# Moving a thirteenth embedding table from row gathers to the one-hot matmul path, with the unit split, step order and gather pacing adjusted

A Trainium2 kernel in raw Bass, reviewed for correctness before it was run.

## The reference

~~~python
import numpy as np
import jax
import jax.numpy as jnp
def _softmax(x, axis=-1):
    return jax.nn.softmax(x, axis=axis)
def _gelu(x):
    return jax.nn.gelu(x, approximate=True)
def _silu(x):
    return jax.nn.silu(x)
def _sigmoid(x):
    return jax.nn.sigmoid(x)
def _layernorm(x, axis=-1, eps=1e-05):
    m = jnp.mean(x, axis=axis, keepdims=True)
    v = jnp.var(x, axis=axis, keepdims=True)
    return (x - m) / jnp.sqrt(v + eps)
def _scatter_add(tgt, idx, src, axis=0):
    return tgt.at[idx].add(src)
def _segment_sum(src, seg, n):
    return jax.ops.segment_sum(src, seg, n)
kernel_name = 'mk_dlrm_tower_d1_rec_r8_637d7f'
def setup_inputs(seed: int=0):
    np.random.seed(seed)
    _w = jnp.asarray
    def _rec_inputs():
        import jax
        import jax.numpy as jnp
        _tk = jax.random.key(seed)
        dense_ctx = jax.random.normal(jax.random.fold_in(_tk, 190), (512, 16), jnp.float32)
        ids = jnp.stack([jax.random.randint(jax.random.fold_in(_tk, 200 + f), (512,), 0, v, jnp.int32) for f, v in enumerate([1250, 1000, 1000, 1250, 12500, 12500, 1250, 125000, 1000, 12500, 1250, 1250, 1000, 1250, 12500, 1000, 12500, 1000, 1000, 1250, 1250, 12500, 1000, 1000, 1250, 1000, 12500])], axis=1)
        tbl_0 = 0.05 * jax.random.normal(jax.random.fold_in(_tk, 500 + 0), (1250, 128), jnp.float32)
        tbl_1 = 0.05 * jax.random.normal(jax.random.fold_in(_tk, 500 + 1), (1000, 128), jnp.float32)
        tbl_2 = 0.05 * jax.random.normal(jax.random.fold_in(_tk, 500 + 2), (1000, 128), jnp.float32)
        tbl_3 = 0.05 * jax.random.normal(jax.random.fold_in(_tk, 500 + 3), (1250, 128), jnp.float32)
        tbl_4 = 0.05 * jax.random.normal(jax.random.fold_in(_tk, 500 + 4), (12500, 128), jnp.float32)
        tbl_5 = 0.05 * jax.random.normal(jax.random.fold_in(_tk, 500 + 5), (12500, 128), jnp.float32)
        tbl_6 = 0.05 * jax.random.normal(jax.random.fold_in(_tk, 500 + 6), (1250, 128), jnp.float32)
        tbl_7 = 0.05 * jax.random.normal(jax.random.fold_in(_tk, 500 + 7), (125000, 128), jnp.float32)
        tbl_8 = 0.05 * jax.random.normal(jax.random.fold_in(_tk, 500 + 8), (1000, 128), jnp.float32)
        tbl_9 = 0.05 * jax.random.normal(jax.random.fold_in(_tk, 500 + 9), (12500, 128), jnp.float32)
        tbl_10 = 0.05 * jax.random.normal(jax.random.fold_in(_tk, 500 + 10), (1250, 128), jnp.float32)
        tbl_11 = 0.05 * jax.random.normal(jax.random.fold_in(_tk, 500 + 11), (1250, 128), jnp.float32)
        tbl_12 = 0.05 * jax.random.normal(jax.random.fold_in(_tk, 500 + 12), (1000, 128), jnp.float32)
        tbl_13 = 0.05 * jax.random.normal(jax.random.fold_in(_tk, 500 + 13), (1250, 128), jnp.float32)
        tbl_14 = 0.05 * jax.random.normal(jax.random.fold_in(_tk, 500 + 14), (12500, 128), jnp.float32)
        tbl_15 = 0.05 * jax.random.normal(jax.random.fold_in(_tk, 500 + 15), (1000, 128), jnp.float32)
        tbl_16 = 0.05 * jax.random.normal(jax.random.fold_in(_tk, 500 + 16), (12500, 128), jnp.float32)
        tbl_17 = 0.05 * jax.random.normal(jax.random.fold_in(_tk, 500 + 17), (1000, 128), jnp.float32)
        tbl_18 = 0.05 * jax.random.normal(jax.random.fold_in(_tk, 500 + 18), (1000, 128), jnp.float32)
        tbl_19 = 0.05 * jax.random.normal(jax.random.fold_in(_tk, 500 + 19), (1250, 128), jnp.float32)
        tbl_20 = 0.05 * jax.random.normal(jax.random.fold_in(_tk, 500 + 20), (1250, 128), jnp.float32)
        tbl_21 = 0.05 * jax.random.normal(jax.random.fold_in(_tk, 500 + 21), (12500, 128), jnp.float32)
        tbl_22 = 0.05 * jax.random.normal(jax.random.fold_in(_tk, 500 + 22), (1000, 128), jnp.float32)
        tbl_23 = 0.05 * jax.random.normal(jax.random.fold_in(_tk, 500 + 23), (1000, 128), jnp.float32)
        tbl_24 = 0.05 * jax.random.normal(jax.random.fold_in(_tk, 500 + 24), (1250, 128), jnp.float32)
        tbl_25 = 0.05 * jax.random.normal(jax.random.fold_in(_tk, 500 + 25), (1000, 128), jnp.float32)
        tbl_26 = 0.05 * jax.random.normal(jax.random.fold_in(_tk, 500 + 26), (12500, 128), jnp.float32)
        _rk = jax.random.fold_in(_tk, 7)
        W_top1 = 0.0521996 * jax.random.normal(jax.random.fold_in(_tk, 801), (367, 512), jnp.float32)
        W_top2 = 0.0441942 * jax.random.normal(jax.random.fold_in(_tk, 802), (512, 256), jnp.float32)
        W_top3 = 0.0625 * jax.random.normal(jax.random.fold_in(_tk, 803), (256, 1), jnp.float32)
        b_top1 = jnp.zeros((512,), jnp.float32)
        b_top2 = jnp.zeros((256,), jnp.float32)
        return (dense_ctx, ids, tbl_0, tbl_1, tbl_2, tbl_3, tbl_4, tbl_5, tbl_6, tbl_7, tbl_8, tbl_9, tbl_10, tbl_11, tbl_12, tbl_13, tbl_14, tbl_15, tbl_16, tbl_17, tbl_18, tbl_19, tbl_20, tbl_21, tbl_22, tbl_23, tbl_24, tbl_25, tbl_26, W_top1, b_top1, W_top2, b_top2, W_top3)
    dense_ctx, ids, tbl_0, tbl_1, tbl_2, tbl_3, tbl_4, tbl_5, tbl_6, tbl_7, tbl_8, tbl_9, tbl_10, tbl_11, tbl_12, tbl_13, tbl_14, tbl_15, tbl_16, tbl_17, tbl_18, tbl_19, tbl_20, tbl_21, tbl_22, tbl_23, tbl_24, tbl_25, tbl_26, W_top1, b_top1, W_top2, b_top2, W_top3 = _rec_inputs()
    def _L0_rec_setup():
        import jax, jax.numpy as jnp
        import numpy as np
        key = jax.random.key(seed)
        B, F, D = (2048, 27, 128)
        inputs = jax.random.normal(key, (B, F, D), dtype=jnp.float32)
        return {'inputs': inputs, 'num_feas': F}
    _L0_rec_all = _L0_rec_setup()
    _L0_rec_in = {k: v for k, v in _L0_rec_all.items() if k in ()}
    del _L0_rec_all
    return {'dense_ctx': dense_ctx, 'ids': ids, 'tbl_0': tbl_0, 'tbl_1': tbl_1, 'tbl_2': tbl_2, 'tbl_3': tbl_3, 'tbl_4': tbl_4, 'tbl_5': tbl_5, 'tbl_6': tbl_6, 'tbl_7': tbl_7, 'tbl_8': tbl_8, 'tbl_9': tbl_9, 'tbl_10': tbl_10, 'tbl_11': tbl_11, 'tbl_12': tbl_12, 'tbl_13': tbl_13, 'tbl_14': tbl_14, 'tbl_15': tbl_15, 'tbl_16': tbl_16, 'tbl_17': tbl_17, 'tbl_18': tbl_18, 'tbl_19': tbl_19, 'tbl_20': tbl_20, 'tbl_21': tbl_21, 'tbl_22': tbl_22, 'tbl_23': tbl_23, 'tbl_24': tbl_24, 'tbl_25': tbl_25, 'tbl_26': tbl_26, 'W_top1': W_top1, 'b_top1': b_top1, 'W_top2': W_top2, 'b_top2': b_top2, 'W_top3': W_top3}
def reference(dense_ctx, ids, tbl_0, tbl_1, tbl_2, tbl_3, tbl_4, tbl_5, tbl_6, tbl_7, tbl_8, tbl_9, tbl_10, tbl_11, tbl_12, tbl_13, tbl_14, tbl_15, tbl_16, tbl_17, tbl_18, tbl_19, tbl_20, tbl_21, tbl_22, tbl_23, tbl_24, tbl_25, tbl_26, W_top1, b_top1, W_top2, b_top2, W_top3):
    import jax
    import jax.numpy as jnp
    def _L0_rec_ref(inputs, num_feas):
        import jax, jax.numpy as jnp
        import numpy as np
        dot_products = jnp.einsum('bnd,bmd->bnm', inputs, inputs)
        r, c = np.tril_indices(num_feas, k=-1)
        flat_interactions = dot_products[:, c, r]
        return flat_interactions
    e = jnp.stack([tbl_0[ids[:, 0]], tbl_1[ids[:, 1]], tbl_2[ids[:, 2]], tbl_3[ids[:, 3]], tbl_4[ids[:, 4]], tbl_5[ids[:, 5]], tbl_6[ids[:, 6]], tbl_7[ids[:, 7]], tbl_8[ids[:, 8]], tbl_9[ids[:, 9]], tbl_10[ids[:, 10]], tbl_11[ids[:, 11]], tbl_12[ids[:, 12]], tbl_13[ids[:, 13]], tbl_14[ids[:, 14]], tbl_15[ids[:, 15]], tbl_16[ids[:, 16]], tbl_17[ids[:, 17]], tbl_18[ids[:, 18]], tbl_19[ids[:, 19]], tbl_20[ids[:, 20]], tbl_21[ids[:, 21]], tbl_22[ids[:, 22]], tbl_23[ids[:, 23]], tbl_24[ids[:, 24]], tbl_25[ids[:, 25]], tbl_26[ids[:, 26]]], axis=1)
    z = _L0_rec_ref(e, 27)
    z = z.reshape(z.shape[0], -1)
    h = jnp.concatenate([z, dense_ctx], axis=1)
    h = jnp.maximum(h @ W_top1 + b_top1, 0.0)
    h = jnp.maximum(h @ W_top2 + b_top2, 0.0)
    y = h @ W_top3
    return y
_drawn_inputs = setup_inputs
def setup_inputs(seed=0):
    import zlib
    import numpy as np
    out = dict(_drawn_inputs(seed))
    spreads = {'b_top1': (0.0, 0.1), 'b_top2': (0.0, 0.1)}
    factors = {}
    for name, (base, spread) in spreads.items():
        noise = np.random.default_rng([zlib.crc32(name.encode()), seed]).standard_normal(out[name].shape)
        drawn = base * np.exp(spread * noise) if base else spread * noise
        out[name] = jnp.asarray(drawn.astype(out[name].dtype))
    for name, factor in factors.items():
        out[name] = (out[name] * factor).astype(out[name].dtype)
    return out
~~~

## The kernel before

This version passed the check below.

~~~python
from contextlib import ExitStack
import concourse.bass as bass
from concourse import mybir
F32 = mybir.dt.float32
F32R = mybir.dt.float32r
I32 = mybir.dt.int32
ALU = mybir.AluOpType
ACT = mybir.ActivationFunctionType
B, F, D = 512, 27, 128
DENSE, H1, H2 = 16, 512, 256
P = 128
STRIP = 32
BANK = 512
M1, M2 = H1 // P, H2 // P
TILES = [(b, P) for b in range(0, B, P)]
TP = 125
TP_EVEN = TP // 16 * 16
FOUND = [(1, 0, 8), (2, 0, 8), (8, 0, 8), (12, 0, 8), (15, 0, 8), (17, 0, 8), (18, 0, 8), (22, 0, 8), (23, 0,
         8), (25, 0, 8), (0, 128, 10), (3, 128, 10)]
JOBS = [(s0, B - s0) for _, s0, _ in FOUND]
CHUNKS = [c for _, _, c in FOUND]
MOST = max(CHUNKS)
NEEDED = [len([1 for s0, _ in JOBS if s0 <= b0]) for b0, _ in TILES]
MARK_SIZE = 1024
def chunks(n):
    return 1 << (MARK_SIZE // n).bit_length() - 1
UNITS = [(j, c, c + chunks(n)) for j, (_, n) in enumerate(JOBS) for c in range(0, CHUNKS[j], chunks(n))]
def units_of(j):
    return [u for u in UNITS if u[0] == j]
HALF = [units_of(j)[(len(units_of(j)) + 1) // 2][1] for j in range(len(JOBS))]
def chunks_in(j, h):
    return (0, HALF[j]) if h == 0 else (HALF[j], CHUNKS[j])
def units_in(j, h):
    return [u for u in units_of(j) if (u[1] >= HALF[j]) == bool(h)]
BY_ACT = [u for u in UNITS if u[0] >= 1 and u[2] == CHUNKS[u[0]]]
BY_DVE = [u for u in UNITS if u not in BY_ACT]
MB = 8
MARK_BUFS, RAW_BUFS, SPLIT_BUFS, ROW_BUFS = MB, 3, 3, 2
IDS_BANKS, AWAY_BUFS = 3, 2
def through(units, j):
    return len([u for u in units if u[0] <= j])
def lows(j):
    return 2 * j + 1
PLACES = [f for f in range(F) if f not in [x for x, _, _ in FOUND]] + [f for f, _, _ in FOUND[::-1]]
def place_of(j):
    return F - 1 - j
N_GATHERED = [F - n for n in NEEDED]
SLOTS = max(N_GATHERED)
AT_ID = [sum(N_GATHERED[:i]) for i in range(len(TILES))]
PER_BANK = BANK // P
F_PITCH = -(-F // PER_BANK) * PER_BANK
GROUPS = [[range(g, min(g + PER_BANK, ng)) for g in range(0, ng, PER_BANK)] for ng in N_GATHERED]
RING_BANKS = 3
K_STEPS = (F - 1) // 2
PAIRS = F * K_STEPS
BLOCKS = -(-(PAIRS + DENSE) // P)
PAIRS_IN = [min(P, PAIRS - c * P) for c in range(BLOCKS)]
K_IN = [min(P, PAIRS + DENSE - c * P) for c in range(BLOCKS)]
DENSE_AT = PAIRS_IN[-1]
EARLY = P // K_STEPS + 1
MIDDLE = 2 * P // K_STEPS + 1
WARM_FIRST = 5
WARM_SECOND = 0
GRAM_PARTS = 4
ORDER = """
find 0 0, find 0 1, find 1 0, find 1 1, turn 0 0, find 2 0, find 2 1, find 3 0, find 3 1, find 4 0
turn 0 1, find 4 1, turn 0 2, find 5 0, turn 0 3, find 5 1, turn 0 4, find 6 0, find 6 1, find 7 0
find 7 1, turn 1 0, find 8 0, find 8 1, find 9 0, turn 1 1, find 9 1, find 10 0, turn 1 2, turn 1 3
find 10 1, gram 0 0, gram 0 1, gram 0 2, gram 0 3, find 11 0, find 11 1, turn 2 0, pairs 0 0
pairs 0 1, pairs 0 2, turn 2 1, gram 1 0, gram 1 1, gram 1 2, gram 1 3, l1 0 0, l1 0 1, l1 0 2
l1 0 3, l1 0 4, pairs 1 0, pairs 1 1, pairs 1 2, turn 2 2, l2 0 0, l2 0 1, l1 1 0, l1 1 1, l1 1 2
turn 2 3, l1 1 3, l1 1 4, l3 0, gram 2 0, gram 2 1, gram 2 2, gram 2 3, l2 1 0, l2 1 1, turn 3 0
l3 1, pairs 2 0, pairs 2 1, pairs 2 2, l1 2 0, l1 2 1, l1 2 2, turn 3 1, l1 2 3, l1 2 4, turn 3 2
turn 3 3, gram 3 0, gram 3 1, gram 3 2, gram 3 3, l2 2 0, l2 2 1, pairs 3 0, pairs 3 1, pairs 3 2
l3 2, l1 3 0, l1 3 1, l1 3 2, l1 3 3, l1 3 4, l2 3 0, l2 3 1, l3 3
"""
def steps():
    words = [w.split() for w in ORDER.replace("\n", ",").split(",") if w.strip()]
    return [(kind, *(int(n) for n in at)) for kind, *at in words]
STEPS = steps()
PACE = """
8 marks_used 1, 10 marks_used 3, 12 marks_used 6, 14 marks_used 8, 16 marks_used 10, 18 marks_used 13
20 marks_used 15, 22 marks_used 18, 24 marks_used 20, 26 turned 4, 28 marks_used 25, 30 marks_used 27
32 marks_used 30, 34 turned 6, 36 marks_used 35, 38 products 1, 42 products 2
"""
def paces():
    rows = [w.split() for w in PACE.replace("\n", ",").split(",") if w.strip()]
    return {int(gather): (of, int(value)) for gather, of, value in rows}
def takes(step):
    kind, i, *part = step
    if kind == "find":
        return [(kind, i)] if part[0] == 0 else []
    if kind in ("l1", "l2"):
        return [(kind, i, m) for m in range(M1 if kind == "l1" else M2)] if part[0] == 0 else []
    return [] if kind == "gram" else [step]
RING = [use for s in STEPS for use in takes(s)]
MOVED = [s for s in STEPS if s[0] == "turn" or s[0] == "find" and s[2] == 1]
TURNS = [s for s in STEPS if s[0] == "turn"]
def in_ring(moved):
    return RING.index(moved[:2] if moved[0] == "find" else moved)
LAST_OF = [max(e for e, s in enumerate(MOVED)
               if (s[1] <= i if s[0] == "turn" else JOBS[s[1]][0] <= TILES[i][0])) for i in range(len(TILES))]
FIRST_RING = max(in_ring(s) for s in MOVED[:LAST_OF[0] + 1]) + 1
LAST_OF[0] = max(e for e, s in enumerate(MOVED) if in_ring(s) < FIRST_RING)
LATE_RING = len([use for s in STEPS[:STEPS.index(("find", len(JOBS) - 1, 1))] for use in takes(s)])
def ring_at(use):
    e = RING.index(use)
    if e >= LATE_RING:
        at = (e - LATE_RING) % (IDS_BANKS + RING_BANKS)
        return RING_BANKS + 2 + at if at < IDS_BANKS else at - IDS_BANKS
    return e % (RING_BANKS + 2 if e < FIRST_RING else RING_BANKS)
def marks_order():
    made, used, before = 0, 0, []
    for s in STEPS:
        n = min(len(UNITS), used + MARK_BUFS)
        before.append(UNITS[made:n])
        made = max(made, n)
        if s[0] == "find":
            used += len(units_in(s[1], s[2]))
    return before
def build(nc, ids, found_ids, tables, w1, w2, small, denseT, out):
    ctx = ExitStack()
    with ctx:
        def sb(name, shape, dt=F32):
            return ctx.enter_context(nc.sbuf_tensor(name, shape, dt))
        def pb(name, shape):
            return ctx.enter_context(nc.psum_tensor(name, shape, F32))
        def sem(name):
            return ctx.enter_context(nc.semaphore(name))
        ids_sb = sb("ids_sb", [P, sum(N_GATHERED)], I32)
        rows = sb("rows", [P, ROW_BUFS, SLOTS, D])
        rowsT = sb("rowsT", [P, B, F_PITCH])
        rowsT_f = rowsT[:, :, :].rearrange("p b f -> p f b")
        raw = sb("raw", [TP, RAW_BUFS, MOST * D])
        high = sb("high", [TP, SPLIT_BUFS, MOST * D], F32R)
        low = sb("low", [TP, SPLIT_BUFS, MOST * D], F32R)
        fids = sb("fids", [len(FOUND), B], I32)
        fids_r = sb("fids_r", [P, B], F32R)
        pick = sb("pick", [P, len(FOUND), P], F32R)
        row_no_i = {c: sb(f"row_no_i{c}", [P, c], I32) for c in sorted(set(CHUNKS))}
        row_no = {c: sb(f"row_no{c}", [P, c]) for c in sorted(set(CHUNKS))}
        away = sb("away", [TP, AWAY_BUFS, MARK_SIZE])
        marks = sb("marks", [TP, MARK_BUFS, MARK_SIZE], F32R)
        gram = sb("gram", [P, F + K_STEPS, STRIP])
        pairs = sb("pairs", [P, F, K_STEPS])
        pairs_flat = pairs[:, :, :].rearrange("p a k -> p (a k)")
        zT = sb("zT", [P, BLOCKS, B])
        w1_sb = sb("w1_sb", [P, BLOCKS, H1])
        w2_sb = sb("w2_sb", [P, M1, H2])
        small_sb = sb("small_sb", [P, M1 + M2 + M2])
        b1_sb, b2_sb, w3_sb = small_sb[:, 0:M1], small_sb[:, M1:M1 + M2], small_sb[:, M1 + M2:]
        h1T = sb("h1T", [P, M1, P])
        h2T = sb("h2T", [P, M2, P])
        y_sb = sb("y_sb", [1, B])
        ident = sb("ident", [P, P])
        still = sb("still", [P, P])
        ring = pb("ring", [P, RING_BANKS, BANK])
        ids_ps = pb("ids_ps", [P, IDS_BANKS, BANK])
        gram_ps = pb("gram_ps", [P, STRIP, STRIP])
        ids_in = sem("ids_in")
        fids_in = sem("fids_in")
        first_half_in = [sem(f"first_half_in{h}") for h in range(2)]
        raw_in = [sem(f"raw_in{r}") for r in range(RAW_BUFS)]
        w1_in = sem("w1_in")
        w2_in = sem("w2_in")
        small_in = sem("small_in")
        dense_in = sem("dense_in")
        still_ready = sem("still_ready")
        ident_zero = sem("ident_zero")
        ident_ready = sem("ident_ready")
        row_no_made = sem("row_no_made")
        row_no_ready = sem("row_no_ready")
        gram_cleared = sem("gram_cleared")
        pick_ready = sem("pick_ready")
        fids_cleared = sem("fids_cleared")
        fids_ready = sem("fids_ready")
        row_in = [[sem(f"row_in{r}_{s}") for s in range(SLOTS)] for r in range(ROW_BUFS)]
        high_ready = sem("high_ready")
        low_ready = sem("low_ready")
        spread = sem("spread")
        first_marked = sem("first_marked")
        marked = sem("marked")
        marked_too = sem("marked_too")
        away_ready = sem("away_ready")
        marks_used = sem("marks_used")
        turned = sem("turned")
        taken = sem("taken")
        products = sem("products")
        gram_part = sem("gram_part")
        regrouped = sem("regrouped")
        repeated = sem("repeated")
        early_ready = sem("early_ready")
        middle_ready = sem("middle_ready")
        late_ready = sem("late_ready")
        paired = sem("paired")
        z_ready = sem("z_ready")
        z_ready_too = sem("z_ready_too")
        l1_done = sem("l1_done")
        h1_ready = sem("h1_ready")
        l2_done = sem("l2_done")
        h2_ready = sem("h2_ready")
        h2_ready_too = sem("h2_ready_too")
        l3_done = sem("l3_done")
        y_ready = sem("y_ready")
        out_done = sem("out_done")
        def ring_bank(use):
            at = ring_at(use)
            if at < RING_BANKS:
                return ring[:, at, :]
            if at >= RING_BANKS + 2:
                return ids_ps[:, at - RING_BANKS - 2, :]
            at = (at - RING_BANKS) * STRIP // 2
            return gram_ps[:, at:at + STRIP // 2, :].rearrange("p g j -> p (g j)")
        def mark_of(unit, c):
            n = JOBS[unit[0]][1]
            return marks[:, UNITS.index(unit) % MARK_BUFS, (c - unit[1]) * n:(c - unit[1] + 1) * n]
        def marks_of(unit):
            j, c0, c1 = unit
            return marks[:, UNITS.index(unit) % MARK_BUFS, 0:(c1 - c0) * JOBS[j][1]].rearrange(
                "p (c b) -> p c b", c=c1 - c0)
        def window(n, a0, a1):
            flat = gram[0:n, :, :].rearrange("p j i -> p (j i)")
            start = flat[:, (a0 + 1) * STRIP + a0:]
            return bass.AP(start.tensor, start.offset,
                           [list(start.ap[0]), [STRIP + 1, a1 - a0], [STRIP, K_STEPS]])
        block = ctx.enter_context(nc.Block())
        @block.sync
        def _(sp):
            sp.dma_start(ids_sb[:, :], ids).then_inc(ids_in, 16)
            for k, (f, _, c) in enumerate(FOUND):
                if k >= RAW_BUFS:
                    sp.wait_ge(low_ready, lows(k - RAW_BUFS))
                    if k == RAW_BUFS:
                        sp.wait_ge(marks_used, len(units_in(0, 0)))
                whole = tables[f].rearrange("(p r) d -> p (r d)", r=c)
                if k == 0:
                    for h in range(2):
                        d0, d1 = (x * D for x in chunks_in(k, h))
                        for p0, p1 in ((0, TP_EVEN), (TP_EVEN, TP)):
                            sp.dma_start(raw[p0:p1, k, d0:d1], whole[p0:p1, d0:d1]).then_inc(first_half_in[h], 16)
                else:
                    for p0, p1 in ((0, TP_EVEN), (TP_EVEN, TP)):
                        sp.dma_start(raw[p0:p1, k % RAW_BUFS, 0:c * D],
                                     whole[p0:p1, :]).then_inc(raw_in[k % RAW_BUFS], 16)
                if k == 1:
                    sp.dma_start(small_sb[:, :], small).then_inc(small_in, 16)
                if k == 4:
                    sp.dma_start(zT[DENSE_AT:DENSE_AT + DENSE, BLOCKS - 1, :], denseT).then_inc(dense_in, 16)
                if 4 <= k < 4 + BLOCKS:
                    c = k - 4
                    whole_16 = K_IN[c] // 16 * 16
                    for p0, p1 in ((0, whole_16), (whole_16, K_IN[c])):
                        if p1 > p0:
                            sp.dma_start(w1_sb[p0:p1, c, :], w1[c * P + p0:c * P + p1, :]).then_inc(w1_in, 16)
                if k == 4 + BLOCKS:
                    sp.dma_start(w2_sb[:, :, :], w2.rearrange("(m p) n -> p m n", p=P)).then_inc(w2_in, 16)
            sp.wait_ge(y_ready, len(TILES))
            sp.dma_start(out, y_sb[:, :]).then_inc(out_done, 16)
            sp.wait_ge(out_done, 16)
        @block.gpsimd
        def _(pool):
            nc.gpsimd.memset(still[:, :], 0.0).then_inc(still_ready, 1)
            nc.gpsimd.memset(ident[:, :], 0.0).then_inc(ident_zero, 1)
            pool.wait_ge(ident_zero, 1)
            nc.gpsimd.affine_select(out=ident[:, :], in_=ident[:, :], compare_op=ALU.not_equal, fill=1.0,
                                    base=0, pattern=[[-1, P]], channel_multiplier=1).then_inc(ident_ready, 1)
            for c in row_no_i:
                nc.gpsimd.iota(row_no_i[c][:, :], pattern=[[1, c]], base=0,
                               channel_multiplier=c).then_inc(row_no_made, 1)
            for i, (_, n) in enumerate(TILES):
                if i == 0:
                    pool.wait_ge(ids_in, 16)
                for s in range(N_GATHERED[i]):
                    if i >= ROW_BUFS and s % PER_BANK == 0:
                        pool.wait_ge(turned, TURNS.index(("turn", i - ROW_BUFS, s // PER_BANK)) + 1)
                    of, value = paces().get(AT_ID[i] + s, ("", 0))
                    if of == "marks_used":
                        pool.wait_ge(marks_used, value)
                    if of == "turned":
                        pool.wait_ge(turned, value)
                    if of == "l1_done":
                        pool.wait_ge(l1_done, value)
                    if of == "paired":
                        pool.wait_ge(paired, value)
                    if of == "gram_part":
                        pool.wait_ge(gram_part, value)
                    if of == "products":
                        pool.wait_ge(products, value)
                    nc.gpsimd.indirect_dma_start(
                        out=rows[0:n, i % ROW_BUFS, s, :], out_offset=None, in_=tables[PLACES[s]],
                        in_offset=bass.IndirectOffsetOnAxis(ap=ids_sb[0:n, AT_ID[i] + s:AT_ID[i] + s + 1], axis=0),
                    ).then_inc(row_in[i % ROW_BUFS][s], 16)
        @block.tensor
        def _(pe):
            def use_ring(use):
                at = RING.index(use)
                held = [x for x in RING[:at] if ring_at(x) == ring_at(use)]
                if held:
                    kind, i, *part = held[-1]
                    if kind == "pairs":
                        wait_z(i, part[0])
                    elif kind == "l1":
                        pe.wait_ge(h1_ready, M1 * i + part[0] + 1)
                    elif kind == "l2":
                        wait_h2(i, part[0])
                    elif kind == "l3":
                        pe.wait_ge(y_ready, i + 1)
                    else:
                        pe.wait_ge(taken, MOVED.index(("find", i, 1) if kind == "find" else held[-1]) + 1)
                return ring_bank(use)
            def wait_z(i, c):
                if c == 1:
                    pe.wait_ge(z_ready_too, i + 1)
                else:
                    pe.wait_ge(z_ready, 2 * i + c // 2 + 1)
            def wait_h2(i, m):
                pe.wait_ge(h2_ready_too if m else h2_ready, i + 1)
            def spread_ids(j):
                b0, n = JOBS[j]
                if j >= IDS_BANKS:
                    pe.wait_ge(marked, through(BY_DVE, j - IDS_BANKS))
                if j - IDS_BANKS >= 1:
                    pe.wait_ge(away_ready, j - IDS_BANKS)
                if j == IDS_BANKS:
                    pe.wait_ge(pick_ready, 2)
                nc.tensor.matmul(ids_ps[:, j % IDS_BANKS, 0:n], pick[:, j, :], fids_r[:, b0:b0 + n],
                                 start=True, stop=True).then_inc(spread, 1)
            def warm(times, bank):
                for _ in range(times):
                    nc.tensor.matmul(bank[:, 0:P], still[:, :], still[:, :], start=True, stop=True)
            pe.wait_ge(still_ready, 1)
            warm(WARM_FIRST, ring[:, 0, :])
            pe.wait_ge(fids_ready, 1)
            pe.wait_ge(pick_ready, 1)
            for j in range(IDS_BANKS):
                spread_ids(j)
            warm(WARM_SECOND, ring[:, 0, :])
            pe.wait_ge(ident_ready, 1)
            pe.wait_ge(gram_cleared, 1)
            for step in STEPS:
                kind, i = step[:2]
                if kind == "find":
                    _, n = JOBS[i]
                    half = step[2]
                    bank = use_ring(("find", i)) if half == 0 else ring_bank(("find", i))
                    if (i, half) == (0, 0):
                        pe.wait_ge(first_half_in[0], 32)
                    else:
                        pe.wait_ge(low_ready, lows(i) - 1 + half)
                    for unit in units_in(i, half):
                        _, c0, c1 = unit
                        if c1 == CHUNKS[i] and i + IDS_BANKS < len(JOBS):
                            spread_ids(i + IDS_BANKS)
                        if unit in BY_ACT:
                            pe.wait_ge(marked_too, BY_ACT.index(unit) + 1)
                        elif unit == UNITS[0]:
                            pe.wait_ge(first_marked, 1)
                        else:
                            pe.wait_ge(marked, BY_DVE.index(unit) + 1)
                        for c in range(c0, c1):
                            if unit == UNITS[0] and c == c0 + 1:
                                pe.wait_ge(marked, 1)
                            if (i, half) == (0, 0):
                                last = nc.tensor.matmul(bank[:, 0:n], raw[:, 0, c * D:(c + 1) * D],
                                                        mark_of(unit, c).bitcast(F32), start=c == 0, stop=False)
                                continue
                            for part in (high, low):
                                last = nc.tensor.matmul(
                                    bank[:, 0:n], part[:, i % SPLIT_BUFS, c * D:(c + 1) * D], mark_of(unit, c),
                                    start=c == 0 and part is high, stop=c == CHUNKS[i] - 1 and part is low)
                        last.then_inc(marks_used, 1)
                elif kind == "turn":
                    n = TILES[i][1]
                    bank = use_ring(step)
                    for m, s in enumerate(GROUPS[i][step[2]]):
                        pe.wait_ge(row_in[i % ROW_BUFS][s], 16 * (i // ROW_BUFS + 1))
                        last = nc.tensor.transpose(bank[:, m * n:(m + 1) * n],
                                                   rows[0:n, i % ROW_BUFS, s, :], ident[0:n, 0:n])
                    last.then_inc(turned, 1)
                elif kind == "gram":
                    b0, n = TILES[i]
                    part = step[2]
                    if part == 0:
                        pe.wait_ge(taken, LAST_OF[i] + 1)
                        if i >= 1:
                            pe.wait_ge(regrouped, 2 * i)
                    for g in range(part * STRIP // GRAM_PARTS, (part + 1) * STRIP // GRAM_PARTS):
                        for s in range(n // STRIP):
                            places = rowsT[:, b0 + s * STRIP + g, 0:F]
                            last = nc.tensor.matmul(gram_ps[s * STRIP:s * STRIP + F, g, 0:F], places, places,
                                                    start=True, stop=True)
                    last.then_inc(products if part == GRAM_PARTS - 1 else gram_part, 1)
                elif kind == "pairs":
                    n = TILES[i][1]
                    bank = use_ring(step)
                    c = step[2]
                    if c == 0:
                        pe.wait_ge(early_ready, i + 1)
                    elif c == 1:
                        pe.wait_ge(middle_ready, i + 1)
                    else:
                        pe.wait_ge(late_ready, i + 1)
                    nc.tensor.transpose(bank[0:PAIRS_IN[c], 0:n], pairs_flat[0:n, c * P:c * P + PAIRS_IN[c]],
                                        ident[0:n, 0:n]).then_inc(paired, 1)
                elif kind == "l1":
                    b0, n = TILES[i]
                    part = step[2]
                    if part == 0:
                        if i == 0:
                            pe.wait_ge(w1_in, 16 * (BLOCKS + 1))
                            pe.wait_ge(dense_in, 16)
                        banks = [use_ring(use) for use in takes(step)]
                        wait_z(i, 0)
                        for m in range(M1):
                            nc.tensor.matmul(banks[m][:, 0:n], w1_sb[0:K_IN[0], 0, m * P:(m + 1) * P],
                                             zT[0:K_IN[0], 0, b0:b0 + n], start=True, stop=False)
                    else:
                        m = part - 1
                        for c in range(1, BLOCKS):
                            if m == 0:
                                wait_z(i, c)
                            last = nc.tensor.matmul(ring_bank(("l1", i, m))[:, 0:n],
                                                    w1_sb[0:K_IN[c], c, m * P:(m + 1) * P],
                                                    zT[0:K_IN[c], c, b0:b0 + n],
                                                    start=False, stop=c == BLOCKS - 1)
                        last.then_inc(l1_done, 1)
                elif kind == "l2":
                    n = TILES[i][1]
                    half = step[2]
                    if i == 0 and half == 0:
                        pe.wait_ge(w2_in, 16)
                    if half == 0:
                        banks = [use_ring(use) for use in takes(step)]
                    else:
                        banks = [ring_bank(("l2", i, m)) for m in range(M2)]
                    for c in range(half * M1 // 2, (half + 1) * M1 // 2):
                        pe.wait_ge(h1_ready, M1 * i + c + 1)
                        for m in range(M2):
                            last = nc.tensor.matmul(banks[m][:, 0:n], w2_sb[:, c, m * P:(m + 1) * P],
                                                    h1T[:, c, 0:n], start=c == 0, stop=c == M1 - 1)
                            if c == M1 - 1:
                                last.then_inc(l2_done, 1)
                elif kind == "l3":
                    n = TILES[i][1]
                    bank = use_ring(step)
                    for c in range(M2):
                        wait_h2(i, c)
                        last = nc.tensor.matmul(bank[0:1, 0:n], w3_sb[:, c:c + 1], h2T[:, c, 0:n],
                                                start=c == 0, stop=c == M2 - 1)
                    last.then_inc(l3_done, 1)
        @block.vector
        def _(dve):
            def pick_for(j0, j1):
                nc.vector.tensor_copy(pick[:, j0:j1, :], ident[:, j0:j1].rearrange("p (k o) -> p k o", o=1)
                                      .to_broadcast([P, j1 - j0, P])).then_inc(pick_ready, 1)
            nc.vector.memset(gram_ps[:, :, :], 0.0).then_inc(gram_cleared, 1)
            nc.vector.memset(fids_r[:, :].bitcast(F32), 0.0).then_inc(fids_cleared, 1)
            dve.wait_ge(ident_ready, 1)
            pick_for(0, IDS_BANKS)
            dve.wait_ge(fids_cleared, 1)
            dve.wait_ge(fids_in, 16)
            nc.vector.tensor_copy(fids_r[0:len(FOUND), :], fids[:, :]).then_inc(fids_ready, 1)
            dve.wait_ge(row_no_made, len(row_no))
            for c in row_no:
                nc.vector.tensor_copy(row_no[c][:, :], row_no_i[c][:, :]).then_inc(row_no_ready, 1)
            dve.wait_ge(row_no_ready, len(row_no))
            def subtract(j, h):
                dve.wait_ge(high_ready, j + 1)
                d0, d1 = (x * D for x in chunks_in(j, h))
                nc.vector.tensor_tensor(low[:, j % SPLIT_BUFS, d0:d1], raw[:, j % RAW_BUFS, d0:d1],
                                        high[:, j % SPLIT_BUFS, d0:d1].bitcast(F32),
                                        ALU.subtract).then_inc(low_ready, 1)
            def mark(unit):
                j, c0, c1 = unit
                n = JOBS[j][1]
                u = UNITS.index(unit)
                if c0 == 0:
                    dve.wait_ge(spread, j + 1)
                    if j >= 1:
                        dve.wait_ge(away_ready, j)
                if u >= MARK_BUFS:
                    dve.wait_ge(marks_used, u - MARK_BUFS + 1)
                if u == 0:
                    nc.vector.tensor_tensor(mark_of(unit, 0), ids_ps[0:TP, 0, 0:n],
                                            row_no[CHUNKS[j]][0:TP, 0:1].to_broadcast([TP, n]),
                                            ALU.is_equal).then_inc(first_marked, 1)
                    c0 = 1
                which = row_no[CHUNKS[j]][0:TP, c0:c1].rearrange("p (c o) -> p c o", o=1)
                index = ids_ps[0:TP, j % IDS_BANKS, 0:n].rearrange("p (o b) -> p o b", o=1)
                nc.vector.tensor_tensor(marks_of(unit)[:, c0 - c1:, :], index.to_broadcast([TP, c1 - c0, n]),
                                        which.to_broadcast([TP, c1 - c0, n]), ALU.is_equal).then_inc(marked, 1)
                if c0 in (0, HALF[j]) and (j, c0) != (0, 0):
                    subtract(j, int(c0 != 0))
                if u == 1:
                    pick_for(IDS_BANKS, len(FOUND))
            for step, units in zip(STEPS, marks_order()):
                kind, i, *more = step
                for unit in units:
                    if unit in BY_DVE:
                        mark(unit)
                if kind == "gram" and more[0] == GRAM_PARTS - 1:
                    n = TILES[i][1]
                    dve.wait_ge(products, i + 1)
                    if i >= 1:
                        dve.wait_ge(late_ready, i)
                        dve.wait_ge(paired, BLOCKS * i)
                    for j0, j1 in ((0, K_STEPS), (K_STEPS, F)):
                        nc.vector.transpose(gram[0:n, j0:j1, :], gram_ps[0:n, :, j0:j1].rearrange("p s j -> p j s"),
                                            ).then_inc(regrouped, 1)
                    dve.wait_ge(regrouped, 2 * i + 2)
                    nc.vector.tensor_copy(pairs[0:n, 0:EARLY, :], window(n, 0, EARLY)).then_inc(early_ready, 1)
                    dve.wait_ge(repeated, i + 1)
                    nc.vector.tensor_copy(pairs[0:n, EARLY:MIDDLE, :],
                                          window(n, EARLY, MIDDLE)).then_inc(middle_ready, 1)
                elif kind == "pairs":
                    b0, n = TILES[i]
                    c = more[0]
                    if c != 1:
                        dve.wait_ge(paired, BLOCKS * i + c + 1)
                        nc.vector.tensor_copy(zT[0:PAIRS_IN[c], c, b0:b0 + n],
                                              ring_bank(step)[0:PAIRS_IN[c], 0:n]).then_inc(z_ready, 1)
                elif kind == "l2" and more[0] == 1:
                    n = TILES[i][1]
                    if i == 0:
                        dve.wait_ge(small_in, 16)
                    dve.wait_ge(l2_done, M2 * i + 2)
                    nc.vector.tensor_scalar(h2T[:, 1, 0:n], ring_bank(("l2", i, 1))[:, 0:n], b2_sb[:, 1:2], 0.0,
                                            ALU.add, ALU.max).then_inc(h2_ready_too, 1)
        @block.scalar
        def _(act):
            nc.scalar.dma_start(fids[:, :], found_ids).then_inc(fids_in, 16)
            act.wait_ge(ident_ready, 1)
            nc.scalar.activation(h2T[:, 0, 0:1], ident[:, 0:1], ACT.Abs)
            def split(k):
                if k >= RAW_BUFS:
                    act.wait_ge(raw_in[k % RAW_BUFS], 32 * (k // RAW_BUFS + (k % RAW_BUFS > 0)))
                else:
                    act.wait_ge(raw_in[k], 32)
                if k >= SPLIT_BUFS:
                    act.wait_ge(marks_used, through(UNITS, k - SPLIT_BUFS))
                nc.scalar.copy(high[:, k % SPLIT_BUFS, 0:CHUNKS[k] * D],
                               raw[:, k % RAW_BUFS, 0:CHUNKS[k] * D]).then_inc(high_ready, 1)
            def distances(unit):
                j, c0, c1 = unit
                n = JOBS[j][1]
                if j == 1:
                    act.wait_ge(row_no_ready, len(row_no))
                act.wait_ge(spread, j + 1)
                if j - AWAY_BUFS >= 1:
                    act.wait_ge(marked_too, j - AWAY_BUFS)
                for c in range(c0, c1):
                    last = nc.scalar.activation(away[:, j % AWAY_BUFS, (c - c0) * n:(c - c0 + 1) * n],
                                                ids_ps[0:TP, j % IDS_BANKS, 0:n],
                                                ACT.Abs, bias=row_no[CHUNKS[j]][0:TP, c:c + 1], scale=-1.0)
                last.then_inc(away_ready, 1)
            def mark(unit):
                j, c0, c1 = unit
                n = JOBS[j][1]
                u = UNITS.index(unit)
                act.wait_ge(away_ready, j)
                if u >= MARK_BUFS:
                    act.wait_ge(marks_used, u - MARK_BUFS + 1)
                nc.scalar.activation(marks[:, u % MARK_BUFS, 0:(c1 - c0) * n],
                                     away[:, j % AWAY_BUFS, 0:(c1 - c0) * n], ACT.Relu, bias=1.0, scale=-1.0).then_inc(marked_too, 1)
            distances(BY_ACT[0])
            act.wait_ge(first_half_in[1], 32)
            nc.scalar.copy(high[:, 0, HALF[0] * D:CHUNKS[0] * D],
                           raw[:, 0, HALF[0] * D:CHUNKS[0] * D]).then_inc(high_ready, 1)
            mark(BY_ACT[0])
            distances(BY_ACT[1])
            turns = 0
            for step, units in zip(STEPS, marks_order()):
                kind, i = step[:2]
                for unit in units:
                    if unit[1] == 0 and unit[0] + 1 < SPLIT_BUFS:
                        split(unit[0] + 1)
                if kind == "find" and step[2] == 1:
                    b0, n = JOBS[i]
                    if i + 3 < len(JOBS):
                        distances(BY_ACT[i + 2])
                    act.wait_ge(marks_used, through(UNITS, i))
                    nc.scalar.copy(rowsT_f[:, place_of(i), b0:b0 + n],
                                   ring_bank(("find", i))[:, 0:n]).then_inc(taken, 1)
                    if i + 2 < len(JOBS):
                        mark(BY_ACT[i + 1])
                    if i + SPLIT_BUFS < len(JOBS):
                        split(i + SPLIT_BUFS)
                elif kind == "turn":
                    b0, n = TILES[i]
                    group = GROUPS[i][step[2]]
                    turns += 1
                    act.wait_ge(turned, turns)
                    src = ring_bank(step)[:, 0:len(group) * n]
                    nc.scalar.copy(rowsT[:, b0:b0 + n, group[0]:group[-1] + 1],
                                   src.rearrange("p (f b) -> p b f", b=n)).then_inc(taken, 1)
                elif kind == "gram" and step[2] == GRAM_PARTS - 1:
                    n = TILES[i][1]
                    act.wait_ge(regrouped, 2 * i + 1)
                    nc.scalar.copy(gram[0:n, F:F + K_STEPS, K_STEPS:F],
                                   gram[0:n, 0:K_STEPS, K_STEPS:F]).then_inc(repeated, 1)
                    act.wait_ge(repeated, i + 1)
                    act.wait_ge(regrouped, 2 * i + 2)
                    nc.scalar.copy(pairs[0:n, MIDDLE:F, :], window(n, MIDDLE, F)).then_inc(late_ready, 1)
                elif kind == "pairs" and step[2] == 1:
                    b0, n = TILES[i]
                    act.wait_ge(paired, BLOCKS * i + 2)
                    nc.scalar.copy(zT[0:PAIRS_IN[1], 1, b0:b0 + n],
                                   ring_bank(step)[0:PAIRS_IN[1], 0:n]).then_inc(z_ready_too, 1)
                elif kind == "l1" and step[2] > 0:
                    n = TILES[i][1]
                    m = step[2] - 1
                    if i == 0 and m == 0:
                        act.wait_ge(small_in, 16)
                    act.wait_ge(l1_done, M1 * i + m + 1)
                    nc.scalar.activation(h1T[:, m, 0:n], ring_bank(("l1", i, m))[:, 0:n], ACT.Relu,
                                         bias=b1_sb[:, m:m + 1]).then_inc(h1_ready, 1)
                elif kind == "l2" and step[2] == 1:
                    n = TILES[i][1]
                    act.wait_ge(l2_done, M2 * i + 1)
                    nc.scalar.activation(h2T[:, 0, 0:n], ring_bank(("l2", i, 0))[:, 0:n], ACT.Relu,
                                         bias=b2_sb[:, 0:1]).then_inc(h2_ready, 1)
                elif kind == "l3":
                    b0, n = TILES[i]
                    act.wait_ge(l3_done, i + 1)
                    nc.scalar.copy(y_sb[0:1, b0:b0 + n], ring_bank(step)[0:1, 0:n]).then_inc(y_ready, 1)
def kernel(**inputs):
    import concourse.bacc as bacc
    import numpy as np
    from concourse.bass_utils import run_bass_kernel_spmd
    order = []
    for a in range(F):
        for k in range(1, K_STEPS + 1):
            low, high = sorted((PLACES[a], PLACES[(a + k) % F]))
            order.append(high * (high - 1) // 2 + low)
    order += range(PAIRS, PAIRS + DENSE)
    ids = np.asarray(inputs["ids"])
    w1 = np.asarray(inputs["W_top1"])
    b1, b2, w3 = (np.asarray(inputs[n]) for n in ("b_top1", "b_top2", "W_top3"))
    arrays = {
        "ids": np.concatenate([ids[b0:b0 + n, PLACES[:ng]] for (b0, n), ng in zip(TILES, N_GATHERED)], axis=1),
        "found_ids": np.ascontiguousarray(ids[:, [f for f, _, _ in FOUND]].T),
        **{f"tbl_{f}": np.asarray(inputs[f"tbl_{f}"]) for f in range(F)},
        "w1": np.ascontiguousarray(w1[order]),
        "w2": np.asarray(inputs["W_top2"]),
        "small": np.concatenate([x.reshape(-1, P).T for x in (b1, b2, w3)], axis=1),
        "denseT": np.ascontiguousarray(np.asarray(inputs["dense_ctx"]).T),
    }
    nc = bacc.Bacc("TRN2", target_bir_lowering=False, num_devices=1)
    at = {n: nc.dram_tensor(n, a.shape, mybir.dt.from_np(a.dtype), kind="ExternalInput").ap()
          for n, a in arrays.items()}
    out = nc.dram_tensor("y", (1, B), F32, kind="ExternalOutput").ap()
    build(nc, at["ids"], at["found_ids"], [at[f"tbl_{f}"] for f in range(F)],
          at["w1"], at["w2"], at["small"], at["denseT"], out)
    result = run_bass_kernel_spmd(nc, [arrays], core_ids=[0])
    return result.results[0]["y"].reshape(B, 1)
~~~

## The change

Table 6, with 1250 rows, is now looked up by one-hot matmul for batch rows 256 to 511, so tiles 2 and 3 each gather 14 rows per sample instead of 15. With 256 columns a mark unit holds four chunks, so the unit list clips its last unit at ten chunks. The half point is chosen so that the second half still begins with a unit marked by the Vector engine. The new find step sits between the gram of tile 1 and the first layer of tile 0, and one more pacing wait spreads the gathers of tile 3.

~~~diff
--- before.py
+++ after.py
@@ -15,20 +15,20 @@
 TILES = [(b, P) for b in range(0, B, P)]
 TP = 125
 TP_EVEN = TP // 16 * 16
 FOUND = [(1, 0, 8), (2, 0, 8), (8, 0, 8), (12, 0, 8), (15, 0, 8), (17, 0, 8), (18, 0, 8), (22, 0, 8), (23, 0,
-         8), (25, 0, 8), (0, 128, 10), (3, 128, 10)]
+         8), (25, 0, 8), (0, 128, 10), (3, 128, 10), (6, 256, 10)]
 JOBS = [(s0, B - s0) for _, s0, _ in FOUND]
 CHUNKS = [c for _, _, c in FOUND]
 MOST = max(CHUNKS)
 NEEDED = [len([1 for s0, _ in JOBS if s0 <= b0]) for b0, _ in TILES]
 MARK_SIZE = 1024
 def chunks(n):
     return 1 << (MARK_SIZE // n).bit_length() - 1
-UNITS = [(j, c, c + chunks(n)) for j, (_, n) in enumerate(JOBS) for c in range(0, CHUNKS[j], chunks(n))]
+UNITS = [(j, c, min(c + chunks(n), CHUNKS[j])) for j, (_, n) in enumerate(JOBS) for c in range(0, CHUNKS[j], chunks(n))]
 def units_of(j):
     return [u for u in UNITS if u[0] == j]
-HALF = [units_of(j)[(len(units_of(j)) + 1) // 2][1] for j in range(len(JOBS))]
+HALF = [units_of(j)[min((len(units_of(j)) + 1) // 2, len(units_of(j)) - 2)][1] for j in range(len(JOBS))]
 def chunks_in(j, h):
     return (0, HALF[j]) if h == 0 else (HALF[j], CHUNKS[j])
 def units_in(j, h):
     return [u for u in units_of(j) if (u[1] >= HALF[j]) == bool(h)]
@@ -66,23 +66,23 @@
 find 0 0, find 0 1, find 1 0, find 1 1, turn 0 0, find 2 0, find 2 1, find 3 0, find 3 1, find 4 0
 turn 0 1, find 4 1, turn 0 2, find 5 0, turn 0 3, find 5 1, turn 0 4, find 6 0, find 6 1, find 7 0
 find 7 1, turn 1 0, find 8 0, find 8 1, find 9 0, turn 1 1, find 9 1, find 10 0, turn 1 2, turn 1 3
 find 10 1, gram 0 0, gram 0 1, gram 0 2, gram 0 3, find 11 0, find 11 1, turn 2 0, pairs 0 0
-pairs 0 1, pairs 0 2, turn 2 1, gram 1 0, gram 1 1, gram 1 2, gram 1 3, l1 0 0, l1 0 1, l1 0 2
-l1 0 3, l1 0 4, pairs 1 0, pairs 1 1, pairs 1 2, turn 2 2, l2 0 0, l2 0 1, l1 1 0, l1 1 1, l1 1 2
-turn 2 3, l1 1 3, l1 1 4, l3 0, gram 2 0, gram 2 1, gram 2 2, gram 2 3, l2 1 0, l2 1 1, turn 3 0
-l3 1, pairs 2 0, pairs 2 1, pairs 2 2, l1 2 0, l1 2 1, l1 2 2, turn 3 1, l1 2 3, l1 2 4, turn 3 2
-turn 3 3, gram 3 0, gram 3 1, gram 3 2, gram 3 3, l2 2 0, l2 2 1, pairs 3 0, pairs 3 1, pairs 3 2
-l3 2, l1 3 0, l1 3 1, l1 3 2, l1 3 3, l1 3 4, l2 3 0, l2 3 1, l3 3
+pairs 0 1, pairs 0 2, turn 2 1, gram 1 0, gram 1 1, gram 1 2, gram 1 3, find 12 0, find 12 1, l1 0 0
+l1 0 1, l1 0 2, l1 0 3, l1 0 4, pairs 1 0, pairs 1 1, pairs 1 2, turn 2 2, l2 0 0, l2 0 1, l1 1 0
+l1 1 1, l1 1 2, turn 2 3, l1 1 3, l1 1 4, l3 0, gram 2 0, gram 2 1, gram 2 2, gram 2 3, l2 1 0
+l2 1 1, turn 3 0, l3 1, pairs 2 0, pairs 2 1, pairs 2 2, l1 2 0, l1 2 1, l1 2 2, turn 3 1, l1 2 3
+l1 2 4, turn 3 2, turn 3 3, gram 3 0, gram 3 1, gram 3 2, gram 3 3, l2 2 0, l2 2 1, pairs 3 0
+pairs 3 1, pairs 3 2, l3 2, l1 3 0, l1 3 1, l1 3 2, l1 3 3, l1 3 4, l2 3 0, l2 3 1, l3 3
 """
 def steps():
     words = [w.split() for w in ORDER.replace("\n", ",").split(",") if w.strip()]
     return [(kind, *(int(n) for n in at)) for kind, *at in words]
 STEPS = steps()
 PACE = """
 8 marks_used 1, 10 marks_used 3, 12 marks_used 6, 14 marks_used 8, 16 marks_used 10, 18 marks_used 13
 20 marks_used 15, 22 marks_used 18, 24 marks_used 20, 26 turned 4, 28 marks_used 25, 30 marks_used 27
-32 marks_used 30, 34 turned 6, 36 marks_used 35, 38 products 1, 42 products 2
+32 marks_used 30, 34 turned 6, 36 marks_used 35, 38 products 1, 42 products 2, 52 products 3
 """
 def paces():
     rows = [w.split() for w in PACE.replace("\n", ",").split(",") if w.strip()]
     return {int(gather): (of, int(value)) for gather, of, value in rows}
~~~

## The check

The check is the build for the chip, then a run in the instruction-level simulator with its race detector on. The run must end, and the outputs must be finite and agree with the reference within bounds. The ways it can end:

A. it passes
B. a data race: two accesses to the same memory (SBUF, PSUM or DRAM) that nothing orders, a PSUM bank conflict among them
C. a semaphore race: a wait that different increments can meet, or an increment or clear that is not ordered with a wait and can change what the wait sees
D. deadlock or hang: instructions wait on each other for ever, whether the build finds the cycle, the simulator stops, or the run times out
E. NaN or inf turns up in an output or on the way
F. wrong values: finite, but they differ from the reference by more than the check allows
G. a read of memory that was never written or still holds another tile's data, or an access out of bounds
H. the build refuses the kernel: no space, an operand or instruction that the hardware rules do not allow, or a check of the builder such as low-precision accumulation
I. the chip stops the program with an error

## The review, before the run

**Derived tables.** `chunks(256)` is 4, so job 12 has units (12,0,4), (12,4,8) and (12,8,10), numbered 50 to 52 of 53. `HALF[12]` is `units_of(12)[min(2, 1)][1]` = 4. Four-unit and five-unit jobs keep 4 and 6. `N_GATHERED` is [17, 15, 14, 14] and `AT_ID` is [0, 17, 32, 46]. `place_of(12)` = 14, which is table 6 in `PLACES`. Tiles 0 and 1 gather place 14; the find copy writes it for columns 256:512. Every place is written once.

**Subtracts.** `if c0 in (0, HALF[j])` runs only for DVE units. (12,0,4) and (12,4,8) are both in `BY_DVE`, so both halves of `low` are produced. `low_ready` reaches 24 and then 25, matching `lows(12) - 1 + half`. Under the old half formula the second subtract would fall on the ACT unit and never run; the `min` closes that.

**Raw, high, low slot 0.** SP waits `low_ready` 19, which is job 9 fully subtracted. `raw_in[0]` then goes 96 to 128, and `split(12)` waits 32*4 = 128. `split(12)` also waits `marks_used` 40, so job 9's matmuls have finished with `high` and `low`.

**ids_ps bank 0.** `spread_ids(12)` is issued inside find 9 1. It waits `marked` 31 (4 + 9*3) and `away_ready` 9, so both readers of job 9 are done. ACT reads the bank in `distances(BY_ACT[11])`. DVE reads it only after `away_ready` 12, so the two engines do not share the bank in time.

**Marks slots.** Unit 50 waits `marks_used` 43, unit 51 waits 44 and unit 52 waits 45. All are met by find 10, before PE needs these marks. `marked` 40 and 41 and `marked_too` 12 are the values PE waits for.

**Least trusted place: the PSUM ring.** `LATE_RING` moves from 21 to 27, so later bank assignments change.
- Find 12 is use 26, in ring bank 2. The previous holder is pairs 0 1, covered by `z_ready_too` 1.
- Uses 27 to 29 (l1 0) take the ids banks with no holder to wait for. PE has already waited `marked` 41 and `marked_too` 12 in find 12 1. Those follow every ids read by DVE and ACT.
- Use 30 takes ring bank 0 after pairs 0 2, with `z_ready` 2.
- Use 32 reuses bank 2 after `taken` 24, which is find 12 1 in `MOVED`.
- Uses 33 to 69 were followed at period six. Each waits on a consumer whose producer precedes it in PE order. Turn 2 3 (ids 2) and turn 3 1 (ring 0), issued inside open l1 groups, land outside those groups' four banks.

**Deadlock.** At the turn 1 2 step DVE needs `spread` 13, `away_ready` 12, `marks_used` 43 and `high_ready` 13. PE and ACT reach these in find 9 1 and find 10 0, which need only earlier DVE work. ACT's unit 49 mark waits `marks_used` 42, inside find 10 0. Gather 52 (tile 3, slot 6) waits `products` 3. Gram 2 precedes turn 3 1, its first consumer, and turn 3 0 needs only gathers 46 to 49.

**Gram.** `LAST_OF` is [16, 20, 25, 29]. Tile 1 need not wait for find 12, and tile 2 does through `taken` 26. The find 12 copy starts at column 256, outside gram 1's reads.

**Rows.** Groups of 14 end at slots 12 and 13. The `turned` waits still cover every reused slot, and `row_in` counts are 16 and 32.

**Space and shapes.** SBUF totals about 202,000 bytes per partition against about 213,000 usable (the Trainium skill's SBUF page gives about 208 KiB). PSUM stays at eight banks. 1250 = 125 * 10. `pick`, `fids` and the host arrays all scale with `len(FOUND)`.

**Numerics.** The marks are exact for ids below 1250. The high/low split is the one already in use, and the pair order is rebuilt from `PLACES`.

Chances: A 0.89, B 0.03, C 0.01, D 0.03, E 0.005, F 0.015, G 0.005, H 0.01, I 0.005.

Forecast: A

## The result

The version passed the check. It also gave the right result on a Trainium2 chip.

## An earlier try

An earlier version of this change deadlocked:

~~~text
DeadlockException: Deadlock detected!
simulate(): machine quiescent with 8 timeline(s) still parked — deadlock:
  core 0 I-100: parked on SemWait { wait: SyncWait { sync_type: semaphore, id: 180, ant_name: Some("y_ready"), wait_mode: sem_ge_imm, wait_value: Some(4), wait_reg: None }, receive_overhead_ns: 0 }
  core 0 I-1022: parked on SemWait { wait: SyncWait { sync_type: semaphore, id: 155, ant_name: Some("low_ready"), wait_mode: sem_ge_imm, wait_value: Some(25), wait_reg: None }, receive_overhead_ns: 12 }
  core 0 I-1696: parked on SemWait { wait: SyncWait { sync_type: semaphore, id: 171, ant_name: Some("paired"), wait_mode: sem_ge_imm, wait_value: Some(4), wait_reg: None }, receive_overhead_ns: 7 }
  core 0 I-1698: parked on DeviceAcquire { device: Engine { engine: DVE, component: WAIT_STAGE }, role: OTHER, parts: DeviceParts { mask: 65535, mode: 0 } }
  core 0 I-1700: parked on DeviceAcquire { device: Engine { engine: DVE, component: WAIT_STAGE }, role: OTHER, parts: DeviceParts { mask: 65535, mode: 0 } }
[cut]
~~~

From that version to this one:

~~~diff
--- before.py
+++ after.py
@@ -27,7 +27,7 @@
 UNITS = [(j, c, min(c + chunks(n), CHUNKS[j])) for j, (_, n) in enumerate(JOBS) for c in range(0, CHUNKS[j], chunks(n))]
 def units_of(j):
     return [u for u in UNITS if u[0] == j]
-HALF = [units_of(j)[(len(units_of(j)) + 1) // 2][1] for j in range(len(JOBS))]
+HALF = [units_of(j)[min((len(units_of(j)) + 1) // 2, len(units_of(j)) - 2)][1] for j in range(len(JOBS))]
 def chunks_in(j, h):
     return (0, HALF[j]) if h == 0 else (HALF[j], CHUNKS[j])
 def units_in(j, h):
~~~

## Which parts matter

Each of these was run through the same check:

- the change without its part at lines 19 to 19 (from `8), (25, 0, 8), (0, 128, 10), (3, 128, 10)]`) of the kernel before: was refused by the build ("IndexError: list index out of range /   line 101, in <module>: LAST_OF = [max(e for e, s in enumerate(MOVED) /   line 102, in <genexpr>: if (s[1] <= i if s[0] == "turn" else JOBS[s[1]][0] <= TILES[i][0])) for i in range(len(TILES))]")
- the change without its part at lines 27 to 30 (from `UNITS = [(j, c, c + chunks(n)) for j, (_, n) in enumerate(JOBS) for c `) of the kernel before: was refused by the build ("IndexError: slice (Some(1280), Some(1408), None) for dimension 2 is out of range [0, 1280] for [125, 3, 1280] /   line 652, in kernel: build(nc, at["ids"], at["found_ids"], [at[f"tbl_{f}"] for f in range(F)], /   line 293, in build: @block.tensor")
- the change without its part at lines 70 to 75 (from `pairs 0 1, pairs 0 2, turn 2 1, gram 1 0, gram 1 1, gram 1 2, gram 1 3`) of the kernel before: was refused by the build ("ValueError: ('find', 12, 1) is not in list /   line 105, in <module>: LATE_RING = len([use for s in STEPS[:STEPS.index(("find", len(JOBS) - 1, 1))] for use in takes(s)])")

## Why

**The half point.** This is the place the earlier try decides. Job 12 covers 256 columns, so a unit holds four chunks and ten chunks make the units (12,0,4), (12,4,8) and (12,8,10). The last ends at `CHUNKS[12]`, so it belongs to `BY_ACT`; the other two are in `BY_DVE`.

The `low` halves come only from the Vector engine's `mark`, at `if c0 in (0, HALF[j]) and (j, c0) != (0, 0):`. A half whose first unit is ACT's therefore gets no subtract.

The earlier try had `HALF = [units_of(j)[(len(units_of(j)) + 1) // 2][1] ...`. For three units this is index 2, so `HALF[12]` was 8 and the second half held only ACT's unit. Job 0 raises `low_ready` once, jobs 1 to 11 raise it 22 times, and job 12 would raise it once: 24 in all.

PE asks for `lows(i) - 1 + half` at find 12 1, which is 25, and the report shows a wait for `low_ready` 25. SP's largest `low_ready` wait is 19, so this one is PE's.

In `ORDER`, find 12 1 stands before pairs 1 0. The Vector engine, past its job 12 marks, had reached its wait for `paired` 4, which is BLOCKS * 1 + 0 + 1, the transpose of pairs 1 0. So the Vector engine waited for PE, and PE waited for an increment that no instruction makes. SP's wait for `y_ready` 4 is the end of the same stall.

The only difference from that try is `min(..., len(units_of(j)) - 2)`. It makes `HALF[12]` 4, so (12,4,8) opens the second half and subtract 25 exists. Jobs with four or five units keep 4 and 6.

**The clipped unit.** `min(c + chunks(n), CHUNKS[j])` ends the last unit at 10. With lines 27 to 30 left out, the build refused slice 1280 to 1408 of `[0, 1280]`, which is chunk 10 of a ten-chunk table. That run dropped both the clip and the half point; the slice error belongs to the clip.

**Table and step list.** These must change together. Without the `FOUND` entry, `JOBS[s[1]][0]` ran past its list; without the new `ORDER`, `LATE_RING` could not find its step. Both failed at build.

**Banks.** `LATE_RING` is taken from `("find", len(JOBS) - 1, 1)`, so it moves from 21 to 27 with the new job. The ids banks join the ring only after find 12 1, where PE has waited for `marked` 41 and `marked_too` 12. These follow every read of `ids_ps`. A limit left at 21 would give turn 2 0 ids bank 0, which holds job 12's ids (not run). Find 12 itself is use 26, in ring bank 2, behind `z_ready_too` 1 for pairs 0 1.

**Reused raw and split slots.** SP reloads slot 0 after `low_ready` 19. `split(12)` waits for `raw_in[0]` 128 and `marks_used` 40, so job 9 is finished in all three buffers.

**Tile dependence.** `LAST_OF` is computed from `JOBS` and `MOVED`. Gram 2 waits for `taken` 26, which includes find 12 at 24. Gram 1 reads columns 128 to 255, outside find 12's copy.

**Not settled.** No run drops the pace entry `52 products 3`. By the code it cannot block, because gram 2 precedes turn 3 1 in `ORDER`; what it gains is not shown. A job with only two units would get `HALF` 0 and an empty first half, so the new formula does not cover every width (not run).

## On a chip

The version also gave the right result on a Trainium2 chip, so that run, not the simulator pass, settles its values there; nothing shown gives its time. A simulator pass alone would leave open whether ACT's marks come out exactly 0 and 1 through `ACT.Abs` and `ACT.Relu`, since the Trainium skill's ScalarE page describes these results as table-evaluated with a 1-ULP budget.

## The review in hindsight

The forecast of A was right. The deciding step was "Under the old half formula the second subtract would fall on the ACT unit and never run; the `min` closes that." It came from asking which engine marks the first unit of each half, and the earlier try failed on exactly that, at `low_ready` 25. The review had written the same number as the value `low_ready` must reach.

One step is thinner than the rest: "Uses 33 to 69 were followed at period six." No use, bank or wait is listed for most of that range, although the review itself calls the ring the least trusted place. A reader cannot check it from the review's text without redoing it from the code; otherwise the simulator pass and the chip result are what support it. The pace entry, by contrast, was closed with its gather number, its tile and slot, and the place of gram 2 in the order.

## What to carry to other kernels

When work is split over engines by one rule and a side task hangs on one engine's share, check that the side task still runs for every new shape. Here a job with three units left a half with no unit of the engine that subtracts, and the wait for it hung. Count the increments of each semaphore over all jobs and compare the total with the largest wait. When the unit size does not divide a new size, check that the last unit is clipped; here the build refused the slice that ran past the end.
